# A change to a kernel

A Trainium2 kernel in raw Bass. Each change is traced through the code before it is run; then its result is given, and at the end why.

## The inputs

The reference program's inputs, by name, type and shape:

~~~text
x: float32 [4, 512, 256]
ctx_2048: float32 [4, 1024, 512]
mask_S_fk1: float32 [512]
mask_S_fk0: float32 [512]
L0_xattn_Wq: float32 [256, 1024]
L0_xattn_Wk: float32 [512, 1024]
L0_xattn_Wv: float32 [512, 1024]
L0_xattn_Wo: float32 [1024, 256]
L0_xattn_bo: float32 [256]
L0_xattn_token_indices_A: int32 [2]
L0_xattn_token_indices_B: int32 [2]
L1_xattn_wq: float32 [256, 256]
L1_xattn_wk: float32 [512, 64]
L1_xattn_wv: float32 [512, 64]
L1_xattn_wo: float32 [256, 256]
L1_xattn_norm_w: float32 [256]
L2_xattn_Wq: float32 [256, 1024]
L2_xattn_Wk: float32 [512, 1024]
L2_xattn_Wv: float32 [512, 1024]
L2_xattn_Wo: float32 [1024, 256]
L2_xattn_bo: float32 [256]
L2_xattn_token_indices_A: int32 [2]
L2_xattn_token_indices_B: int32 [2]
L3_xattn_Wq: float32 [256, 1024]
L3_xattn_Wk: float32 [512, 1024]
L3_xattn_Wv: float32 [512, 1024]
L3_xattn_Wo: float32 [1024, 256]
L3_xattn_bo: float32 [256]
L3_xattn_token_indices_A: int32 [2]
L3_xattn_token_indices_B: int32 [2]
~~~

## The kernel

This version passes the check below.

~~~python
from contextlib import ExitStack
import concourse.bass as bass
from concourse import mybir
ALU = mybir.AluOpType
ACT = mybir.ActivationFunctionType
F32 = mybir.dt.float32
F16 = mybir.dt.float16
I32 = mybir.dt.int32
AX_X = mybir.AxisListType.X
P = 128
B, TQ, C = 4, 512, 256
TK, CT = 1024, 512
CQ, CK, KT, QT = C // P, CT // P, TK // P, TQ // P
LAYERS, PAIRS, HD, GD = 4, 8, 64, 16
PER = PAIRS * B
N = LAYERS * PER
GROUPED = 1
WIDE = (0, 2, 3)
HALF = 512
RING = 6
SUPPRESS = 20.0
EPS = 1e-5
WS = 64.0
VS = 16.0
QS = HD ** -0.5 / WS
GQS = GD ** -0.5 / WS
WQ0, WK0, WV0 = 0, CQ * P, (CQ + CK) * P
WCOLS = WV0 + CK * P
BIG = 3.0e38
NONE = 4096
N_CONST = 8
FLAG_LO, FLAG_M, FLAG_GQ, FLAG_GK, FLAG_EPS = range(5)
ADDS = KT - 1
def layer_of(p):
    return p // PER
def pair_of(p):
    return p // B
def batch_of(p):
    return p % B
def first_of_wide(p):
    return 0 <= p < N and p % PER == 0 and layer_of(p) != GROUPED
def rms_batch(s):
    b = s - (GROUPED * PER - 2)
    return b if 0 <= b < B else None
def added(kt):
    return max(kt, 1)
def bank_users():
    users = []
    for s in range(-2, N + 1):
        if 0 <= s - 1 < N:
            users += [("pvb", s - 1), ("sum", s - 1)]
        if rms_batch(s) is not None:
            users.append(("ms", rms_batch(s)))
        if 0 <= s + 1 < N:
            users += [("v0", s + 1), ("v1", s + 1)]
        if 0 <= s + 2 < N:
            users.append(("k0", s + 2))
        if 0 <= s < N:
            users.append(("pva", s))
        if 0 <= s - 1 < N:
            users += [("out0", s - 1), ("out1", s - 1)]
        if 0 <= s + 1 < N:
            users.append(("nm", s + 1))
        if 0 <= s + 2 < N:
            users.append(("k1", s + 2))
            if first_of_wide(s + 2):
                users += [("bias", 8 * WIDE.index(layer_of(s + 2)) + i) for i in range(8)]
            users.append(("q", s + 2))
    return users
def reaches(eng, sem, value):
    if value > 0:
        eng.wait_ge(sem, value)
def build(nc, a, out):
    with ExitStack() as ctx:
        def sb(name, shape, dt):
            return ctx.enter_context(nc.sbuf_tensor(name, shape, dt))
        def sem(name):
            return ctx.enter_context(nc.semaphore(name))
        x32 = sb("x32", [P, CQ, B * TQ], F32)
        xh = sb("xh", [P, CQ, B * TQ], F16)
        xl = sb("xl", [P, CQ, B * TQ], F16)
        ctx_h = sb("ctx_h", [P, B, CK, TK], F16)
        ctx_l = sb("ctx_l", [P, B, CK, TK], F16)
        w_raw = sb("w_raw", [P, WCOLS], F32)
        w_h = sb("w_h", [P, 2, WCOLS], F16)
        w_l = sb("w_l", [P, 2, WCOLS], F16)
        wo_raw = sb("wo_raw", [P, C], F32)
        wo_h = sb("wo_h", [P, C], F16)
        wo_l = sb("wo_l", [P, C], F16)
        k_h = sb("k_h", [P, 3, TK], F16)
        k_l = sb("k_l", [P, 3, TK], F16)
        q_h = sb("q_h", [P, 3, TQ], F16)
        q_l = sb("q_l", [P, 3, TQ], F16)
        ext_q = sb("ext_q", [P, 2, TQ], F16)
        ext_k = sb("ext_k", [P, 2, TK], F16)
        bias_m = sb("bias_m", [P, QT, TK], F16)
        v32 = sb("v32", [P, 2, KT, P], F32)
        pt = sb("pt", [P, RING, 2 * TQ], F32)
        acc = sb("acc", [P, 2, 2 * TQ], F32)
        o_un = sb("o_un", [P, 2, TQ], F32)
        rinv = sb("rinv", [P, TQ], F32)
        o_h = sb("o_h", [P, TQ], F16)
        o_l = sb("o_l", [P, TQ], F16)
        nmx = sb("nmx", [P, 2, QT, 2], F32)
        nm_w = sb("nm_w", [P, QT, 2, HD], F16)
        sq = sb("sq", [P, CQ, TQ], F32)
        v_rms = sb("v_rms", [P, TQ], F32)
        y_rms = sb("y_rms", [P, TQ], F32)
        iota = sb("iota_sb", [P, TK], F16)
        ident = sb("ident_sb", [P, P], F16)
        ones = sb("ones_sb", [P, HD], F32)
        mean = sb("mean_sb", [P, P], F32)
        bias_q = sb("bias_q", [P, TQ], F16)
        flags = sb("flags_sb", [P, 5], F32)
        tok_i = sb("tok_i", [P, 3, 4], I32)
        tok_f = sb("tok_f", [P, 3, 4], F32)
        tok_w = sb("tok_w", [P, 3, 4], F32)
        bo = sb("bo_sb", [P, 3 * CQ], F32)
        norm_w = sb("norm_w_sb", [P, CQ], F32)
        stage = [pt[:, 2 * i:2 * i + 2, :].rearrange("p a n -> p (a n)").rearrange("p (c k) -> p c k", c=CK)
                 for i in range(3)]
        STAGE_OF = (0, 1, 2, 0, 1, 2, 1, 2)
        LAST_IN_STAGE = (3, 6, 7)
        mask_t = sq[:, 0, :]
        t_rms = sq[:, 0, :]
        own_t = sq[:].rearrange("p c t -> p (c t)").bitcast(F16)[:, 0:TK]
        other_t = sq[:].rearrange("p c t -> p (c t)").bitcast(F16)[:, TK:2 * TK]
        ps_st = ctx.enter_context(nc.psum_tensor("ps_st", [P, 2, 2, TQ], F32))
        ps_sm = ctx.enter_context(nc.psum_tensor("ps_sm", [P, 2, HALF], F32))
        ps_j = ctx.enter_context(nc.psum_tensor("ps_j", [P, 2, HALF], F32))
        s_const = sem("s_const")
        s_x_in = [sem(f"s_x_in{b}") for b in range(B)]
        s_ctx_in = [sem(f"s_ctx_in{i}") for i in range(3)]
        s_ctx_h = sem("s_ctx_h")
        s_ctx_l = sem("s_ctx_l")
        s_w_in = sem("s_w_in")
        s_wo_in = sem("s_wo_in")
        s_w_h = sem("s_w_h")
        s_w_l = sem("s_w_l")
        s_wo_h = sem("s_wo_h")
        s_wo_l = sem("s_wo_l")
        s_init = sem("s_init")
        s_ext_k = sem("s_ext_k")
        s_dve = sem("s_dve")
        s_act = sem("s_act")
        s_pool = sem("s_pool")
        s_xs = sem("s_xs")
        s_k = sem("s_k")
        s_k_h = sem("s_k_h")
        s_k_l = sem("s_k_l")
        s_q = sem("s_q")
        s_q_h = sem("s_q_h")
        s_q_l = sem("s_q_l")
        s_v = sem("s_v")
        s_v_sb = sem("s_v_sb")
        s_max_mm = sem("s_max_mm")
        s_max = sem("s_max")
        s_nm16 = sem("s_nm16")
        s_nm = sem("s_nm")
        s_ext_q = sem("s_ext_q")
        s_st = sem("s_st")
        s_exp = sem("s_exp")
        s_acc = sem("s_acc")
        s_pva = sem("s_pva")
        s_pva_sb = sem("s_pva_sb")
        s_pvb = sem("s_pvb")
        s_o_un = sem("s_o_un")
        s_sum = sem("s_sum")
        s_sum_sb = sem("s_sum_sb")
        s_rinv = sem("s_rinv")
        s_o = sem("s_o")
        s_o_h = sem("s_o_h")
        s_o_l = sem("s_o_l")
        s_out = sem("s_out")
        s_x = sem("s_x")
        s_bias = sem("s_bias")
        s_bias_sb = sem("s_bias_sb")
        s_sq = sem("s_sq")
        s_ms = sem("s_ms")
        s_ms_sb = sem("s_ms_sb")
        s_rsqrt = sem("s_rsqrt")
        s_xn = sem("s_xn")
        s_done = sem("s_done")
        order = bank_users()
        place = {user: n for n, user in enumerate(order)}
        def bank(kind, p):
            return ps_j[:, place[kind, p] % 2, :]
        def of_batch(t, b):
            return t[:, :, b * TQ:(b + 1) * TQ]
        block = ctx.enter_context(nc.Block())
        @block.sync
        def _(sp):
            def load_ctx(n):
                b, half = n // 2, n % 2
                if n >= 3:
                    earlier = max(m for m in range(n) if STAGE_OF[m] == STAGE_OF[n])
                    sp.wait_ge(s_ctx_l, earlier + 1)
                sp.dma_start(stage[STAGE_OF[n]], a["ctx_t"].rearrange("b (c p) k -> b p c k", p=P)
                             [b, :, :, half * HALF:(half + 1) * HALF]).then_inc(s_ctx_in[STAGE_OF[n]], 16)
            def load_w(w):
                layer, q = w // PAIRS, w % PAIRS
                reaches(sp, s_w_l, w)
                for col, name, chunks in ((WK0, "wk", CK), (WQ0, "wq", CQ), (WV0, "wv", CK)):
                    sp.dma_start(
                        w_raw[:, col:col + chunks * P].rearrange("p (c n) -> p c n", n=P),
                        a[f"{name}{layer}"].rearrange("(c p) n -> p c n", p=P)[:, :, q * P:(q + 1) * P],
                    ).then_inc(s_w_in, 16)
            def load_wo(w):
                layer, q = w // PAIRS, w % PAIRS
                reaches(sp, s_wo_l, w)
                sp.dma_start(wo_raw[:], a[f"wo{layer}"][q * P:(q + 1) * P, :]).then_inc(s_wo_in, 16)
            load_ctx(0)
            for dst, name in ((flags[:], "flags"), (iota[:], "iota"), (tok_i[:], "tokens"), (mask_t, "masks"),
                              (norm_w[:], "norm_w"), (bo[:], "bo"), (ident[:], "ident")):
                sp.dma_start(dst, a[name]).then_inc(s_const, 16)
            load_w(0)
            load_ctx(1)
            for b in range(B):
                if b == 1:
                    load_ctx(2)
                sp.dma_start(of_batch(x32, b), of_batch(a["x_t"].rearrange("(c p) t -> p c t", p=P), b)
                             ).then_inc(s_x_in[b], 16)
            for n in range(3, 6):
                load_ctx(n)
            load_w(1)
            load_wo(0)
            load_ctx(6)
            load_ctx(7)
            for w in range(1, N // B):
                if w + 1 < N // B:
                    load_w(w + 1)
                load_wo(w)
            for b in range(B):
                sp.wait_ge(s_x, 2 * (N - B + b) + 2)
                sp.dma_start(of_batch(out.rearrange("(c p) t -> p c t", p=P), b), of_batch(x32, b)
                             ).then_inc(s_done, 16)
            sp.wait_ge(s_done, 16 * B)
        @block.gpsimd
        def _(pool):
            G = nc.gpsimd
            chain = [0]
            def link(ins):
                chain[0] += 1
                ins.then_inc(s_pool, 1)
                pool.wait_ge(s_pool, chain[0])
            def split_x(layer, b):
                if layer == 0:
                    pool.wait_ge(s_x_in[b], 16)
                    pool.wait_ge(s_const, 16 * (N_CONST - 1))
                else:
                    done = PER * (layer - 1) + PER - B + b
                    pool.wait_ge(s_x, 2 * done + 2)
                    pool.wait_ge(s_q, done + 1)
                if layer == GROUPED:
                    pool.wait_ge(s_xn, b + 1)
                    src = sq[:]
                else:
                    src = of_batch(x32, b)
                link(G.tensor_scalar(of_batch(xh, b), src, 1.0, None, ALU.mult))
                last = G.tensor_tensor(of_batch(xl, b), src, of_batch(xh, b), ALU.subtract)
                if layer != GROUPED:
                    link(last)
                    w = WIDE.index(layer)
                    for c in range(CQ):
                        xb = x32[:, c, b * TQ:(b + 1) * TQ]
                        last = G.tensor_scalar(xb, xb, bo[:, w * CQ + c:w * CQ + c + 1], None, ALU.add)
                last.then_inc(s_xs, 1)
            def add(p, kt):
                n = KT * p + kt
                total = acc[:, p % 2, :]
                pool.wait_ge(s_exp, n + 1)
                if kt == 1:
                    reaches(pool, s_sum, p - 1)
                    first = pt[:, (n - 1) % RING, :]
                else:
                    pool.wait_ge(s_acc, ADDS * p + kt - 1)
                    first = total
                G.tensor_tensor(total, first, pt[:, n % RING, :], ALU.add).then_inc(s_acc, 1)
            def output_lo(p):
                pool.wait_ge(s_o_h, p + 1)
                reaches(pool, s_out, 2 * p)
                G.tensor_tensor(o_l[:], o_un[:, p % 2, :], o_h[:], ALU.subtract).then_inc(s_o_l, 1)
            for s in range(-2, N + 1):
                if 0 <= s + 2 < N and (s + 2) % PER < B and layer_of(s + 2) != GROUPED:
                    split_x(layer_of(s + 2), batch_of(s + 2))
                if 0 <= s < N:
                    for kt in range(1, 4):
                        add(s, kt)
                if 0 <= s - 1:
                    output_lo(s - 1)
                if rms_batch(s) is not None:
                    split_x(GROUPED, rms_batch(s))
                if 0 <= s < N:
                    for kt in range(4, KT):
                        add(s, kt)
        @block.tensor
        def _(pe):
            MM = nc.tensor.matmul
            filled = [0]
            def take(kind, p):
                n = filled[0]
                assert order[n] == (kind, p), (order[n], kind, p)
                filled[0] += 1
                if n >= 2:
                    before, m = order[n - 2]
                    if before == "pvb":
                        pe.wait_ge(s_o_un, m + 1)
                    elif before == "sum":
                        pe.wait_ge(s_sum_sb, m + 1)
                    elif before == "ms":
                        pe.wait_ge(s_ms_sb, m + 1)
                    elif before in ("v0", "v1"):
                        pe.wait_ge(s_v_sb, 2 * m + 1 + int(before[1]))
                    elif before in ("k0", "k1"):
                        pe.wait_ge(s_k_l, 2 * m + 1 + int(before[1]))
                    elif before == "pva":
                        pe.wait_ge(s_pva_sb, m + 1)
                    elif before in ("out0", "out1"):
                        pe.wait_ge(s_x, 2 * m + 1 + int(before[3]))
                    elif before == "nm":
                        pe.wait_ge(s_ext_q, m + 1)
                    elif before == "bias":
                        pe.wait_ge(s_bias_sb, m + 1)
                    else:
                        pe.wait_ge(s_q_l, m + 1)
                return bank(kind, p)
            def products(dst, pairs):
                n = 3 * len(pairs)
                terms = [t for lh, ll, rh, rl in pairs for t in ((lh, rh), (lh, rl), (ll, rh))]
                for i, (l, r) in enumerate(terms):
                    last = MM(dst, l, r, start=i == 0, stop=i == n - 1)
                return last
            def project_k(p, half):
                b, r = batch_of(p), pair_of(p) % 2
                keys = slice(half * HALF, (half + 1) * HALF)
                pe.wait_ge(s_w_l, pair_of(p) + 1)
                pe.wait_ge(s_ctx_l, 2 * b + half + 1)
                dst = take(f"k{half}", p)
                products(dst, [(w_h[:, r, WK0 + c * P:WK0 + (c + 1) * P], w_l[:, r, WK0 + c * P:WK0 + (c + 1) * P],
                                ctx_h[:, b, c, keys], ctx_l[:, b, c, keys]) for c in range(CK)]).then_inc(s_k, 1)
            def project_q(p):
                b, r = batch_of(p), pair_of(p) % 2
                pe.wait_ge(s_xs, B * layer_of(p) + b + 1)
                dst = take("q", p)
                products(dst, [(w_h[:, r, WQ0 + c * P:WQ0 + (c + 1) * P], w_l[:, r, WQ0 + c * P:WQ0 + (c + 1) * P],
                                of_batch(xh, b)[:, c], of_batch(xl, b)[:, c]) for c in range(CQ)]).then_inc(s_q, 1)
            def project_v(p, half):
                b, r = batch_of(p), pair_of(p) % 2
                dst = take(f"v{half}", p)
                for k in range(4):
                    kt = slice((half * 4 + k) * P, (half * 4 + k + 1) * P)
                    last = products(dst[:, k * P:(k + 1) * P],
                                    [(ctx_h[:, b, c, kt], ctx_l[:, b, c, kt],
                                      w_h[:, r, WV0 + c * P:WV0 + (c + 1) * P],
                                      w_l[:, r, WV0 + c * P:WV0 + (c + 1) * P]) for c in range(CK)])
                last.then_inc(s_v, 1)
            def project_out(p, c):
                pe.wait_ge(s_o_l, p + 1)
                pe.wait_ge(s_wo_l, pair_of(p) + 1)
                dst = take(f"out{c}", p)
                cc = slice(c * P, (c + 1) * P)
                products(dst, [(wo_h[:, cc], wo_l[:, cc], o_h[:], o_l[:])]).then_inc(s_out, 1)
            def maxima(p, u):
                t, half, r = u // 2, u % 2, p % 3
                if layer_of(p) == GROUPED:
                    pe.wait_ge(s_k_l, 2 * p + 1 + half)
                    pe.wait_ge(s_q_l, p + 1)
                else:
                    pe.wait_ge(s_k_h, 2 * p + 1 + half)
                    pe.wait_ge(s_q_h, p + 1)
                reaches(pe, s_max, 8 * p + u)
                for h in range(2):
                    d = slice(h * HD, (h + 1) * HD)
                    last = MM(ps_sm[:, h, :], q_h[d, r, t * P:(t + 1) * P], k_h[d, r, half * HALF:(half + 1) * HALF],
                              start=True, stop=True)
                last.then_inc(s_max_mm, 1)
            def rows_of_maxima(p):
                pe.wait_ge(s_nm16, p + 1)
                dst = take("nm", p)
                for t in range(QT):
                    last = MM(dst[:, t * P:(t + 1) * P], nm_w[:, t].rearrange("p h n -> p (h n)"), ident[:],
                              start=True, stop=True)
                last.then_inc(s_nm, 1)
            def scores(p, i):
                r, layer = p % 3, layer_of(p)
                pe.wait_ge(s_ext_q, p + 1)
                if layer != GROUPED:
                    pe.wait_ge(s_ext_k, 1 + WIDE.index(layer))
                else:
                    pe.wait_ge(s_ext_k, 2)
                reaches(pe, s_exp, KT * p + 2 * i)
                buf = 1 if layer in (1, 2) else 0
                for j in range(4):
                    kt, rows = 2 * i + j % 2, slice(32 * j, 32 * j + 32)
                    MM(ps_st[:, j % 2, j // 2, :], ext_k[rows, buf, kt * P:(kt + 1) * P], ext_q[rows, p % 2, :],
                       start=True, stop=False)
                if i == 0:
                    pe.wait_ge(s_q_l, p + 1)
                    pe.wait_ge(s_k_l, 2 * p + 2)
                for side in range(2):
                    kt = 2 * i + side
                    keys = slice(kt * P, (kt + 1) * P)
                    terms = ((k_h, q_h),) if layer == GROUPED else ((k_h, q_h), (k_h, q_l), (k_l, q_h))
                    for k, q in terms:
                        for h in range(2):
                            d = slice(h * HD, (h + 1) * HD)
                            last = MM(ps_st[:, side, h, :], k[d, r, keys], q[d, r, :], start=False, stop=k is terms[-1][0] and q is terms[-1][1])
                    last.then_inc(s_st, 1)
            def attend(p, part):
                pe.wait_ge(s_exp, KT * p + 4 * part + 4)
                pe.wait_ge(s_v_sb, 2 * p + 1 + part)
                dst = take("pvb" if part else "pva", p)
                for k in range(4):
                    kt = part * 4 + k
                    for h in range(2):
                        last = MM(dst[h * HD:(h + 1) * HD, :], v32[:, p % 2, kt, h * HD:(h + 1) * HD],
                                  pt[:, (KT * p + kt) % RING, h * TQ:(h + 1) * TQ], start=k == 0, stop=k == 3)
                last.then_inc(s_pvb if part else s_pva, 1)
            def sums(p):
                pe.wait_ge(s_acc, ADDS * (p + 1))
                dst = take("sum", p)
                for h in range(2):
                    last = MM(dst[h * HD:(h + 1) * HD, :], ones[:], acc[:, p % 2, h * TQ:(h + 1) * TQ], start=True,
                              stop=True)
                last.then_inc(s_sum, 1)
            def mean_squares(b):
                pe.wait_ge(s_sq, b + 1)
                dst = take("ms", b)
                for c in range(CQ):
                    last = MM(dst, mean[:], sq[:, c, :], start=c == 0, stop=c == CQ - 1)
                last.then_inc(s_ms, 1)
            def bias_matrix(layer):
                w = WIDE.index(layer)
                pe.wait_ge(s_ext_k, w + 1)
                buf = 1 if layer == 2 else 0
                for t in range(QT):
                    for half in range(2):
                        dst = take("bias", 8 * w + 2 * t + half)
                        MM(dst, bias_q[0:32, t * P:(t + 1) * P], ext_k[0:32, buf, half * HALF:(half + 1) * HALF],
                           start=True, stop=True).then_inc(s_bias, 1)
            pe.wait_ge(s_const, 16 * (N_CONST - 1))
            pe.wait_ge(s_init, 1)
            for s in range(-2, N + 1):
                now, nxt, far, past = 0 <= s < N, 0 <= s + 1 < N, 0 <= s + 2 < N, 0 <= s - 1 < N
                if now:
                    scores(s, 0)
                if nxt:
                    maxima(s + 1, 0)
                if past:
                    attend(s - 1, 1)
                if nxt:
                    maxima(s + 1, 1)
                if past:
                    sums(s - 1)
                if rms_batch(s) is not None:
                    mean_squares(rms_batch(s))
                if nxt:
                    project_v(s + 1, 0)
                    maxima(s + 1, 2)
                if now:
                    scores(s, 1)
                if nxt:
                    maxima(s + 1, 3)
                    project_v(s + 1, 1)
                    maxima(s + 1, 4)
                if far:
                    project_k(s + 2, 0)
                if nxt:
                    maxima(s + 1, 5)
                if now:
                    scores(s, 2)
                if nxt:
                    maxima(s + 1, 6)
                if now:
                    attend(s, 0)
                if nxt:
                    maxima(s + 1, 7)
                if past:
                    project_out(s - 1, 0)
                    project_out(s - 1, 1)
                if now:
                    scores(s, 3)
                if nxt:
                    rows_of_maxima(s + 1)
                if far:
                    project_k(s + 2, 1)
                    if first_of_wide(s + 2):
                        bias_matrix(layer_of(s + 2))
                    project_q(s + 2)
        @block.scalar
        def _(act):
            A = nc.scalar.activation
            chain = [0]
            def link(ins):
                chain[0] += 1
                ins.then_inc(s_act, 1)
                act.wait_ge(s_act, chain[0])
            def context_hi(n):
                act.wait_ge(s_ctx_in[STAGE_OF[n]], 16 * (1 + STAGE_OF[:n].count(STAGE_OF[n])))
                keys = slice(n % 2 * HALF, (n % 2 + 1) * HALF)
                A(ctx_h[:, n // 2, :, keys], stage[STAGE_OF[n]], ACT.Copy).then_inc(s_ctx_h, 1)
            def weights_hi(w):
                r = w % 2
                act.wait_ge(s_w_in, 48 * (w + 1))
                if w >= 2:
                    gone = B * (w - 1) - 1
                    act.wait_ge(s_v, 2 * gone + 2)
                    act.wait_ge(s_k, 2 * gone + 2)
                    act.wait_ge(s_q, gone + 1)
                if w // PAIRS == GROUPED:
                    for c in range(CQ):
                        cc = slice(WQ0 + c * P, WQ0 + (c + 1) * P)
                        A(w_h[:, r, cc], w_raw[:, cc], ACT.Copy, scale=norm_w[:, c:c + 1])
                    A(w_h[:, r, WK0:], w_raw[:, WK0:], ACT.Copy, scale=WS).then_inc(s_w_h, 1)
                else:
                    A(w_h[:, r], w_raw[:], ACT.Copy, scale=WS).then_inc(s_w_h, 1)
            def wo_hi(w):
                act.wait_ge(s_wo_in, 16 * (w + 1))
                reaches(act, s_out, 2 * B * w)
                A(wo_h[:], wo_raw[:], ACT.Copy, scale=WS).then_inc(s_wo_h, 1)
            def keys_hi(p, half):
                r, keys = p % 3, slice(half * HALF, (half + 1) * HALF)
                act.wait_ge(s_k, 2 * p + 1 + half)
                reaches(act, s_st, KT * (p - 2))
                if layer_of(p) == GROUPED:
                    A(k_l[:, r, keys], bank(f"k{half}", p), ACT.Copy, scale=flags[:, FLAG_GK:FLAG_GK + 1]
                      ).then_inc(s_k_h, 1)
                else:
                    A(k_h[:, r, keys], bank(f"k{half}", p), ACT.Copy, scale=1 / WS).then_inc(s_k_h, 1)
            def queries_hi(p):
                r = p % 3
                act.wait_ge(s_q, p + 1)
                reaches(act, s_st, KT * (p - 2))
                if layer_of(p) == GROUPED:
                    A(q_l[:, r, :], bank("q", p), ACT.Copy, scale=flags[:, FLAG_GQ:FLAG_GQ + 1]).then_inc(s_q_h, 1)
                else:
                    A(q_h[:, r, :], bank("q", p), ACT.Copy, scale=QS).then_inc(s_q_h, 1)
            def values(p, half):
                act.wait_ge(s_v, 2 * p + 1 + half)
                reaches(act, s_pvb if half else s_pva, p - 1)
                A(v32[:, p % 2, half * 4:half * 4 + 4, :], bank(f"v{half}", p).rearrange("p (k d) -> p k d", k=4),
                  ACT.Copy, scale=VS / WS).then_inc(s_v_sb, 1)
            def exponentials(p, kt):
                n = KT * p + kt
                act.wait_ge(s_st, n + 1)
                if n >= RING:
                    q, k = (n - RING) // KT, (n - RING) % KT
                    act.wait_ge(s_pvb if k >= 4 else s_pva, q + 1)
                    act.wait_ge(s_acc, ADDS * q + added(k))
                else:
                    act.wait_ge(s_ctx_l, LAST_IN_STAGE[n // 2] + 1)
                A(pt[:, n % RING, :], ps_st[:, kt % 2].rearrange("p h q -> p (h q)"), ACT.Exp).then_inc(s_exp, 1)
            def sums_out(p):
                act.wait_ge(s_sum, p + 1)
                reaches(act, s_o, p)
                A(rinv[:], bank("sum", p), ACT.Copy).then_inc(s_sum_sb, 1)
            def first_half_out(p):
                act.wait_ge(s_pva, p + 1)
                reaches(act, s_o_l, p - 1)
                A(o_un[:, p % 2, :], bank("pva", p), ACT.Copy).then_inc(s_pva_sb, 1)
            def output_hi(p):
                act.wait_ge(s_o, p + 1)
                reaches(act, s_out, 2 * p)
                A(o_h[:], o_un[:, p % 2, :], ACT.Copy).then_inc(s_o_h, 1)
            def root_mean_squares(b):
                act.wait_ge(s_ms, b + 1)
                reaches(act, s_xn, b)
                A(v_rms[:], bank("ms", b), ACT.Identity, bias=flags[:, FLAG_EPS:FLAG_EPS + 1]).then_inc(s_ms_sb, 1)
                act.wait_ge(s_ms_sb, b + 1)
                link(A(y_rms[:], v_rms[:], ACT.Ln))
                A(y_rms[:], y_rms[:], ACT.Exp, scale=-0.5).then_inc(s_rsqrt, 1)
            def bias_out(layer):
                w = WIDE.index(layer)
                for t in range(QT):
                    for half in range(2):
                        n = 8 * w + 2 * t + half
                        act.wait_ge(s_bias, n + 1)
                        reaches(act, s_max, 8 * PER * layer)
                        A(bias_m[:, t, half * HALF:(half + 1) * HALF], bank("bias", n), ACT.Copy).then_inc(s_bias_sb, 1)
            act.wait_ge(s_const, 16 * (N_CONST - 1))
            act.wait_ge(s_init, 1)
            context_hi(0)
            weights_hi(0)
            for n in range(1, 4):
                context_hi(n)
            for s in range(-2, N + 1):
                now, nxt, far, past = 0 <= s < N, 0 <= s + 1 < N, 0 <= s + 2 < N, 0 <= s - 1 < N
                if nxt:
                    queries_hi(s + 1)
                if s == -1:
                    for n in range(4, 8):
                        context_hi(n)
                if now:
                    exponentials(s, 0)
                    exponentials(s, 1)
                if past:
                    sums_out(s - 1)
                if rms_batch(s) is not None:
                    root_mean_squares(rms_batch(s))
                if nxt:
                    values(s + 1, 0)
                if now:
                    exponentials(s, 2)
                    exponentials(s, 3)
                if nxt:
                    values(s + 1, 1)
                if past:
                    output_hi(s - 1)
                if far:
                    keys_hi(s + 2, 0)
                if now and s % B == 0 and pair_of(s) + 1 < N // B:
                    weights_hi(pair_of(s) + 1)
                if now:
                    exponentials(s, 4)
                    exponentials(s, 5)
                    first_half_out(s)
                    exponentials(s, 6)
                    exponentials(s, 7)
                    if s % B == 0:
                        wo_hi(pair_of(s))
                if far:
                    keys_hi(s + 2, 1)
                    if first_of_wide(s + 2):
                        bias_out(layer_of(s + 2))
        @block.vector
        def _(dve):
            V = nc.vector
            chain = [0]
            def link(ins):
                chain[0] += 1
                ins.then_inc(s_dve, 1)
                dve.wait_ge(s_dve, chain[0])
            def split_lo(dst, src, scale, hi):
                return V.scalar_tensor_tensor(dst, src, scale, hi, ALU.mult, ALU.subtract)
            def flag(i):
                return flags[:, i:i + 1]
            def context_lo(n):
                dve.wait_ge(s_ctx_h, n + 1)
                keys = slice(n % 2 * HALF, (n % 2 + 1) * HALF)
                V.tensor_tensor(ctx_l[:, n // 2, :, keys], stage[STAGE_OF[n]], ctx_h[:, n // 2, :, keys],
                                ALU.subtract).then_inc(s_ctx_l, 1)
            def weights_lo(w):
                r = w % 2
                dve.wait_ge(s_w_h, w + 1)
                if w // PAIRS == GROUPED:
                    for c in range(CQ):
                        cc = slice(WQ0 + c * P, WQ0 + (c + 1) * P)
                        split_lo(w_l[:, r, cc], w_raw[:, cc], norm_w[:, c:c + 1], w_h[:, r, cc])
                    split_lo(w_l[:, r, WK0:], w_raw[:, WK0:], WS, w_h[:, r, WK0:]).then_inc(s_w_l, 1)
                else:
                    split_lo(w_l[:, r], w_raw[:], WS, w_h[:, r]).then_inc(s_w_l, 1)
            def wo_lo(w):
                dve.wait_ge(s_wo_h, w + 1)
                split_lo(wo_l[:], wo_raw[:], WS, wo_h[:]).then_inc(s_wo_l, 1)
            def token_rows(w):
                buf = 1 if w == 1 else 0
                if w == 1:
                    dve.wait_ge(s_init, 1)
                elif w == 2:
                    dve.wait_ge(s_st, KT * PER)
                    dve.wait_ge(s_bias, 8)
                def equal(i):
                    return tok_f[:, w, i:i + 1]
                V.tensor_scalar(own_t, iota[:], equal(0), None, ALU.is_equal)
                link(V.tensor_scalar(other_t, iota[:], equal(2), None, ALU.is_equal))
                V.scalar_tensor_tensor(own_t, iota[:], equal(1), own_t, ALU.is_equal, ALU.max)
                link(V.scalar_tensor_tensor(other_t, iota[:], equal(3), other_t, ALU.is_equal, ALU.max))
                V.scalar_tensor_tensor(ext_k[:, buf, :], own_t, flag(FLAG_M), other_t, ALU.add, ALU.is_gt
                                       ).then_inc(s_ext_k, 1)
                dve.wait_ge(s_ext_k, w + 1)
            def keys_lo(p, half):
                r, keys = p % 3, slice(half * HALF, (half + 1) * HALF)
                dve.wait_ge(s_k_h, 2 * p + 1 + half)
                to, hi = (k_h, k_l) if layer_of(p) == GROUPED else (k_l, k_h)
                split_lo(to[:, r, keys], bank(f"k{half}", p), 1 / WS, hi[:, r, keys]).then_inc(s_k_l, 1)
            def queries_lo(p):
                r = p % 3
                dve.wait_ge(s_q_h, p + 1)
                if layer_of(p) == GROUPED:
                    split_lo(q_h[:, r, :], bank("q", p), GQS, q_l[:, r, :]).then_inc(s_q_l, 1)
                else:
                    split_lo(q_l[:, r, :], bank("q", p), QS, q_h[:, r, :]).then_inc(s_q_l, 1)
            def maxima(p, u):
                t, half = u // 2, u % 2
                dve.wait_ge(s_max_mm, 8 * p + u + 1)
                if u == 0:
                    reaches(dve, s_nm16, p)
                if layer_of(p) == GROUPED:
                    V.tensor_reduce(nmx[:, half, t, :], ps_sm[:], AX_X, ALU.max, negate=True).then_inc(s_max, 1)
                    return
                dve.wait_ge(s_bias_sb, 8 * WIDE.index(layer_of(p)) + u + 1)
                for h in range(2):
                    last = V.tensor_tensor_reduce(
                        out=ps_sm[:, h, :], in0=ps_sm[:, h, :], in1=bias_m[:, t, half * HALF:(half + 1) * HALF], scale=-1.0,
                        scalar=BIG, op0=ALU.add, op1=ALU.min, accum_out=nmx[:, half, t, h:h + 1])
                last.then_inc(s_max, 1)
            def both_halves(p):
                dve.wait_ge(s_max, 8 * p + 8)
                reaches(dve, s_nm, p)
                first, second = (nmx[:, i].rearrange("p t h -> p (t h)").unsqueeze(2).broadcast_to([P, 2 * QT, HD])
                                 for i in range(2))
                V.tensor_tensor(nm_w[:].rearrange("p t h n -> p (t h) n"), first, second, ALU.min).then_inc(s_nm16, 1)
            def extra_rows(p):
                dve.wait_ge(s_nm, p + 1)
                reaches(dve, s_st, KT * (p - 1))
                dst = ext_q[:, p % 2, :]
                if layer_of(p) == GROUPED:
                    V.tensor_scalar(dst, bank("nm", p), flag(FLAG_M), None, ALU.mult).then_inc(s_ext_q, 1)
                else:
                    V.scalar_tensor_tensor(dst, bank("nm", p), flag(FLAG_M), bias_q[:], ALU.mult, ALU.add
                                           ).then_inc(s_ext_q, 1)
            def second_half(p):
                dve.wait_ge(s_pvb, p + 1)
                dve.wait_ge(s_pva_sb, p + 1)
                o = o_un[:, p % 2, :]
                V.tensor_tensor(o, bank("pvb", p), o, ALU.add).then_inc(s_o_un, 1)
            def reciprocal(p, part):
                dve.wait_ge(s_sum_sb, p + 1)
                r = rinv[:, part * 256:(part + 1) * 256]
                V.reciprocal(r, r).then_inc(s_rinv, 1)
            def normalize(p):
                dve.wait_ge(s_rinv, 2 * p + 2)
                dve.wait_ge(s_o_un, p + 1)
                o = o_un[:, p % 2, :]
                V.tensor_tensor(o, o, rinv[:], ALU.mult).then_inc(s_o, 1)
            def add_out(p, c):
                dve.wait_ge(s_out, 2 * p + c + 1)
                reaches(dve, s_x, 2 * (p - B) + c + 1)
                xs = x32[:, c, batch_of(p) * TQ:(batch_of(p) + 1) * TQ]
                V.scalar_tensor_tensor(xs, bank(f"out{c}", p), 1 / (WS * VS), xs, ALU.mult, ALU.add).then_inc(s_x, 1)
            def squares(b):
                dve.wait_ge(s_x, 2 * (GROUPED * PER - B + b) + 2)
                reaches(dve, s_xs, B * GROUPED + b)
                xb = of_batch(x32, b)
                V.tensor_tensor(sq[:], xb, xb, ALU.mult).then_inc(s_sq, 1)
            def normed(b):
                dve.wait_ge(s_rsqrt, b + 1)
                dve.wait_ge(s_ms, b + 1)
                link(V.tensor_tensor(t_rms, y_rms[:], y_rms[:], ALU.mult))
                link(V.tensor_tensor(t_rms, t_rms, v_rms[:], ALU.mult))
                link(V.tensor_scalar(t_rms, t_rms, -0.5, 1.5, ALU.mult, ALU.add))
                link(V.tensor_tensor(y_rms[:], t_rms, y_rms[:], ALU.mult))
                for c in range(CQ):
                    last = V.tensor_tensor(sq[:, c, :], of_batch(x32, b)[:, c], y_rms[:], ALU.mult)
                last.then_inc(s_xn, 1)
            V.memset(ones[:], 1.0)
            V.memset(mean[:], 1.0 / C)
            dve.wait_ge(s_const, 16 * (N_CONST - 1))
            link(V.tensor_scalar(norm_w[:], norm_w[:], WS, None, ALU.mult))
            link(V.tensor_copy(tok_f[:], tok_i[:]))
            link(V.tensor_scalar(tok_w[:], tok_f[:], 0.0, float(TK), ALU.is_lt, ALU.mult))
            link(V.tensor_tensor(tok_f[:], tok_f[:], tok_w[:], ALU.add))
            link(V.tensor_scalar(mask_t, mask_t, -1.0, 1.0, ALU.mult, ALU.add))
            link(V.tensor_scalar(mask_t, mask_t, -SUPPRESS, None, ALU.mult))
            link(V.tensor_copy(bias_q[:], mask_t))
            link(V.tensor_scalar(sq[:, 1, :], bias_q[:], flag(FLAG_LO), None, ALU.mult))
            V.tensor_tensor(bias_q[:], mask_t, sq[:, 1, :], ALU.subtract).then_inc(s_init, 1)
            context_lo(0)
            weights_lo(0)
            context_lo(1)
            dve.wait_ge(s_init, 1)
            token_rows(0)
            context_lo(2)
            context_lo(3)
            for s in range(-2, N + 1):
                now, nxt, far, past = 0 <= s < N, 0 <= s + 1 < N, 0 <= s + 2 < N, 0 <= s - 1 < N
                if nxt:
                    queries_lo(s + 1)
                if s == -1:
                    for n in range(4, 8):
                        context_lo(n)
                if nxt:
                    maxima(s + 1, 0)
                if past:
                    second_half(s - 1)
                if nxt:
                    maxima(s + 1, 1)
                if past:
                    reciprocal(s - 1, 0)
                if nxt:
                    maxima(s + 1, 2)
                    maxima(s + 1, 3)
                if past:
                    reciprocal(s - 1, 1)
                    normalize(s - 1)
                if rms_batch(s) is not None:
                    normed(rms_batch(s))
                if nxt:
                    maxima(s + 1, 4)
                if far:
                    keys_lo(s + 2, 0)
                if now and s % B == 0 and pair_of(s) + 1 < N // B:
                    weights_lo(pair_of(s) + 1)
                if nxt:
                    for u in range(5, 8):
                        maxima(s + 1, u)
                    both_halves(s + 1)
                if past:
                    add_out(s - 1, 0)
                    add_out(s - 1, 1)
                if nxt:
                    extra_rows(s + 1)
                if now and s % B == 0:
                    wo_lo(pair_of(s))
                if far:
                    keys_lo(s + 2, 1)
                if rms_batch(s + 1) is not None:
                    squares(rms_batch(s + 1))
                if s == 4:
                    token_rows(1)
                if s == 2 * PER - 20:
                    token_rows(2)
def constants(np):
    rows = np.arange(P)
    flags = np.zeros((P, 5), np.float32)
    flags[:, FLAG_LO] = np.isin(rows % 32, (1, 3))
    flags[:, FLAG_M] = rows % 32 == 4
    flags[:, FLAG_GQ] = GQS * (rows % HD // GD >= 2)
    flags[:, FLAG_GK] = (rows % HD // GD % 2 == 1) / WS
    flags[:, FLAG_EPS] = EPS
    iota = np.tile(np.arange(TK, dtype=np.float16), (P, 1))
    return {"ident": np.eye(P, dtype=np.float16), "flags": flags, "iota": iota}
def kernel(**inputs):
    import numpy as np
    import concourse.bacc as bacc
    from concourse.bass_utils import run_bass_kernel_spmd
    def get(name):
        return np.ascontiguousarray(inputs[name])
    arrays = constants(np)
    arrays["x_t"] = np.ascontiguousarray(get("x").reshape(B * TQ, C).T)
    arrays["ctx_t"] = np.ascontiguousarray(get("ctx_2048").transpose(0, 2, 1))
    mask_a, mask_b = get("mask_S_fk1"), get("mask_S_fk0")
    masks = np.ones((P, TQ), np.float32)
    tokens = np.full((P, len(WIDE), 4), NONE, np.int32)
    tok = [(get(f"L{layer}_xattn_token_indices_A"), get(f"L{layer}_xattn_token_indices_B")) for layer in WIDE]
    for quarter in range(4):
        r = 32 * quarter
        masks[r:r + 2], masks[r + 2:r + 4] = mask_a, mask_b
        for i, (tok_a, tok_b) in enumerate(tok):
            tokens[r:r + 2, i, 0:2], tokens[r:r + 2, i, 2:4], tokens[r + 2:r + 4, i, 0:2] = tok_a, tok_b, tok_b
    arrays["masks"], arrays["tokens"] = masks, tokens
    for i, layer in enumerate(WIDE):
        for name in ("Wq", "Wk", "Wv", "Wo"):
            arrays[f"{name.lower()}{layer}"] = get(f"L{layer}_xattn_{name}")
    arrays["bo"] = np.ascontiguousarray(
        np.stack([get(f"L{layer}_xattn_bo") for layer in WIDE]).reshape(len(WIDE) * CQ, P).T)
    heads, groups, blocks = 16, 4, HD // GD
    wq = get("L1_xattn_wq").reshape(C, heads, 1, GD)
    arrays["wq1"] = np.ascontiguousarray(np.repeat(wq, blocks, 2).reshape(C, heads * HD))
    wk = get("L1_xattn_wk").reshape(CT, groups, 1, GD)
    arrays["wk1"] = np.ascontiguousarray(np.repeat(wk, heads // groups * blocks, 2).reshape(CT, heads * HD))
    wv = np.zeros((CT, heads, HD), np.float32)
    wv[:, :, :GD] = np.repeat(get("L1_xattn_wv").reshape(CT, groups, GD), heads // groups, 1)
    arrays["wv1"] = wv.reshape(CT, heads * HD)
    wo = np.zeros((heads, HD, C), np.float32)
    wo[:, :GD] = get("L1_xattn_wo").reshape(heads, GD, C)
    arrays["wo1"] = wo.reshape(heads * HD, C)
    arrays["norm_w"] = np.ascontiguousarray(get("L1_xattn_norm_w").reshape(CQ, P).T)
    nc = bacc.Bacc("TRN2", target_bir_lowering=False, num_devices=1)
    a = {k: nc.dram_tensor(k, v.shape, mybir.dt.from_np(v.dtype), kind="ExternalInput").ap()
         for k, v in arrays.items()}
    out = nc.dram_tensor("out_t", (C, B * TQ), F32, kind="ExternalOutput").ap()
    build(nc, a, out)
    got = run_bass_kernel_spmd(nc, [arrays], core_ids=[0]).results[0]["out_t"]
    return np.ascontiguousarray(got.T).reshape(B, TQ, C)
~~~

## The check

Each version is built for the chip and then run in the instruction-level simulator with its race detector on. The run must end, and the outputs must be finite and agree with the reference within bounds. A version can fail by a data race, a semaphore race, a deadlock, NaN or inf, wrong values, a read of memory that it has not written, or a refusal by the build. The simulator fills memory that was never written with NaN and refuses most reads of bytes that still belong to an earlier tile.

## Change 1, to the kernel above

~~~diff
--- before.py
+++ after.py
@@ -54,18 +54,17 @@
         if 0 <= s + 1 < N:
             users += [("v0", s + 1), ("v1", s + 1)]
         if 0 <= s + 2 < N:
-            users.append(("k0", s + 2))
+            users += [("k0", s + 2), ("q", s + 2)]
         if 0 <= s < N:
             users.append(("pva", s))
         if 0 <= s - 1 < N:
             users += [("out0", s - 1), ("out1", s - 1)]
-        if 0 <= s + 1 < N:
-            users.append(("nm", s + 1))
         if 0 <= s + 2 < N:
             users.append(("k1", s + 2))
             if first_of_wide(s + 2):
                 users += [("bias", 8 * WIDE.index(layer_of(s + 2)) + i) for i in range(8)]
-            users.append(("q", s + 2))
+        if 0 <= s + 1 < N:
+            users.append(("nm", s + 1))
     return users
 def reaches(eng, sem, value):
     if value > 0:
@@ -383,29 +382,33 @@
                 last.then_inc(s_nm, 1)
             def scores(p, i):
                 r, layer = p % 3, layer_of(p)
+                if 0 <= p < N:
+                    reaches(pe, s_exp, KT * p + 2 * i)
+                    if i == 0:
+                        pe.wait_ge(s_q_l, p + 1)
+                        pe.wait_ge(s_k_l, 2 * p + 2)
+                for side in range(2):
+                    if 0 <= p < N:
+                        kt = 2 * i + side
+                        keys = slice(kt * P, (kt + 1) * P)
+                        terms = ((k_h, q_h),) if layer == GROUPED else ((k_h, q_h), (k_h, q_l), (k_l, q_h))
+                        for n, (k, q) in enumerate(terms):
+                            for h in range(2):
+                                d = slice(h * HD, (h + 1) * HD)
+                                MM(ps_st[:, side, h, :], k[d, r, keys], q[d, r, :], start=n == 0, stop=False)
+                    if 0 <= p + 1 < N:
+                        maxima(p + 1, 2 * i + side)
+                if not 0 <= p < N:
+                    return
                 pe.wait_ge(s_ext_q, p + 1)
-                if layer != GROUPED:
-                    pe.wait_ge(s_ext_k, 1 + WIDE.index(layer))
-                else:
-                    pe.wait_ge(s_ext_k, 2)
-                reaches(pe, s_exp, KT * p + 2 * i)
+                pe.wait_ge(s_ext_k, 2 if layer == GROUPED else 1 + WIDE.index(layer))
                 buf = 1 if layer in (1, 2) else 0
                 for j in range(4):
                     kt, rows = 2 * i + j % 2, slice(32 * j, 32 * j + 32)
-                    MM(ps_st[:, j % 2, j // 2, :], ext_k[rows, buf, kt * P:(kt + 1) * P], ext_q[rows, p % 2, :],
-                       start=True, stop=False)
-                if i == 0:
-                    pe.wait_ge(s_q_l, p + 1)
-                    pe.wait_ge(s_k_l, 2 * p + 2)
-                for side in range(2):
-                    kt = 2 * i + side
-                    keys = slice(kt * P, (kt + 1) * P)
-                    terms = ((k_h, q_h),) if layer == GROUPED else ((k_h, q_h), (k_h, q_l), (k_l, q_h))
-                    for k, q in terms:
-                        for h in range(2):
-                            d = slice(h * HD, (h + 1) * HD)
-                            last = MM(ps_st[:, side, h, :], k[d, r, keys], q[d, r, :], start=False, stop=k is terms[-1][0] and q is terms[-1][1])
-                    last.then_inc(s_st, 1)
+                    last = MM(ps_st[:, j % 2, j // 2, :], ext_k[rows, buf, kt * P:(kt + 1) * P], ext_q[rows, p % 2, :],
+                              start=False, stop=True)
+                    if j >= 2:
+                        last.then_inc(s_st, 1)
             def attend(p, part):
                 pe.wait_ge(s_exp, KT * p + 4 * part + 4)
                 pe.wait_ge(s_v_sb, 2 * p + 1 + part)
@@ -442,51 +445,33 @@
             pe.wait_ge(s_init, 1)
             for s in range(-2, N + 1):
                 now, nxt, far, past = 0 <= s < N, 0 <= s + 1 < N, 0 <= s + 2 < N, 0 <= s - 1 < N
-                if now:
-                    scores(s, 0)
-                if nxt:
-                    maxima(s + 1, 0)
+                scores(s, 0)
                 if past:
                     attend(s - 1, 1)
-                if nxt:
-                    maxima(s + 1, 1)
-                if past:
                     sums(s - 1)
                 if rms_batch(s) is not None:
                     mean_squares(rms_batch(s))
                 if nxt:
                     project_v(s + 1, 0)
-                    maxima(s + 1, 2)
-                if now:
-                    scores(s, 1)
-                if nxt:
-                    maxima(s + 1, 3)
+                scores(s, 1)
+                if nxt:
                     project_v(s + 1, 1)
-                    maxima(s + 1, 4)
                 if far:
                     project_k(s + 2, 0)
-                if nxt:
-                    maxima(s + 1, 5)
-                if now:
-                    scores(s, 2)
-                if nxt:
-                    maxima(s + 1, 6)
+                    project_q(s + 2)
+                scores(s, 2)
                 if now:
                     attend(s, 0)
-                if nxt:
-                    maxima(s + 1, 7)
                 if past:
                     project_out(s - 1, 0)
                     project_out(s - 1, 1)
-                if now:
-                    scores(s, 3)
-                if nxt:
-                    rows_of_maxima(s + 1)
+                scores(s, 3)
                 if far:
                     project_k(s + 2, 1)
                     if first_of_wide(s + 2):
                         bias_matrix(layer_of(s + 2))
-                    project_q(s + 2)
+                if nxt:
+                    rows_of_maxima(s + 1)
         @block.scalar
         def _(act):
             A = nc.scalar.activation
@@ -585,8 +570,6 @@
                 context_hi(n)
             for s in range(-2, N + 1):
                 now, nxt, far, past = 0 <= s < N, 0 <= s + 1 < N, 0 <= s + 2 < N, 0 <= s - 1 < N
-                if nxt:
-                    queries_hi(s + 1)
                 if s == -1:
                     for n in range(4, 8):
                         context_hi(n)
@@ -604,10 +587,11 @@
                     exponentials(s, 3)
                 if nxt:
                     values(s + 1, 1)
+                if far:
+                    keys_hi(s + 2, 0)
+                    queries_hi(s + 2)
                 if past:
                     output_hi(s - 1)
-                if far:
-                    keys_hi(s + 2, 0)
                 if now and s % B == 0 and pair_of(s) + 1 < N // B:
                     weights_hi(pair_of(s) + 1)
                 if now:
@@ -764,18 +748,14 @@
             context_lo(3)
             for s in range(-2, N + 1):
                 now, nxt, far, past = 0 <= s < N, 0 <= s + 1 < N, 0 <= s + 2 < N, 0 <= s - 1 < N
-                if nxt:
-                    queries_lo(s + 1)
                 if s == -1:
                     for n in range(4, 8):
                         context_lo(n)
                 if nxt:
                     maxima(s + 1, 0)
+                    maxima(s + 1, 1)
                 if past:
                     second_half(s - 1)
-                if nxt:
-                    maxima(s + 1, 1)
-                if past:
                     reciprocal(s - 1, 0)
                 if nxt:
                     maxima(s + 1, 2)
@@ -785,25 +765,27 @@
                     normalize(s - 1)
                 if rms_batch(s) is not None:
                     normed(rms_batch(s))
-                if nxt:
-                    maxima(s + 1, 4)
                 if far:
                     keys_lo(s + 2, 0)
+                    queries_lo(s + 2)
                 if now and s % B == 0 and pair_of(s) + 1 < N // B:
                     weights_lo(pair_of(s) + 1)
                 if nxt:
-                    for u in range(5, 8):
-                        maxima(s + 1, u)
-                    both_halves(s + 1)
+                    maxima(s + 1, 4)
+                    maxima(s + 1, 5)
                 if past:
                     add_out(s - 1, 0)
                     add_out(s - 1, 1)
                 if nxt:
-                    extra_rows(s + 1)
+                    maxima(s + 1, 6)
+                    maxima(s + 1, 7)
+                    both_halves(s + 1)
                 if now and s % B == 0:
                     wo_lo(pair_of(s))
                 if far:
                     keys_lo(s + 2, 1)
+                if nxt:
+                    extra_rows(s + 1)
                 if rms_batch(s + 1) is not None:
                     squares(rms_batch(s + 1))
                 if s == 4:
~~~

### Trace

1. The diff, hunk by hunk.
- `bank_users`: per trip the order becomes pvb, sum, [ms], v0, v1, k0, q, pva, out0, out1, k1, [bias x8], nm. It alters which of the two `ps_j` banks some users get.
- PE `scores`: the k/q products now open the group in `ps_st`, `maxima(p + 1, 2i)` and `(2i+1)` sit inside, and the `ext_k` x `ext_q` matmuls close it with `stop=True`; `s_st` rises on j = 2 and 3.
- PE loop: `project_q(s + 2)` moves right behind `project_k(s + 2, 0)`, and `rows_of_maxima` goes last.
- ACT loop: `queries_hi(s + 1)` at the top goes. `keys_hi(s + 2, 0)` and `queries_hi(s + 2)` now precede `output_hi(s - 1)`.
- DVE loop: `queries_lo(s + 2)` follows `keys_lo(s + 2, 0)`; maxima 4/5, `add_out`, maxima 6/7, `keys_lo(.,1)`, `extra_rows` are reordered.

2. Does PE's `take` order equal `bank_users`? Trip s takes pvb, sum (after `scores(s,0)`), ms, v0, v1, k0, q, pva, out0, out1, k1, bias, nm. The lists agree, at s = -2 too: k0(0), q(0), k1(0), bias 0..7, with no nm because s + 1 = -1. The assert closes this.

3. Is the `ps_st` accumulation group sound? For side 0, h 0, the n = 0 matmul has start=True over all 512 columns and 128 output partitions. Later products and the ext matmul add. The interleaved maxima write `ps_sm`, another tensor with full banks, so their start=True clears nothing here. The ext j = 2 matmul follows j = 0, so side 0 is complete in both h banks at its increment; j = 3 follows j = 1 for side 1. The Trainium skill's PSUM page says MATMULs start and complete in program order. The row groups match as well: h = 0 uses rows 0-63 with ext rows 0-31 or 32-63, and h = 1 uses rows 64-127 with ext rows 64-95 or 96-127. `reaches(pe, s_exp, KT * p + 2 * i)` still precedes the first overwrite. Closed.

4. Can the earlier write of q overrun a live slot? `queries_hi(s+2)` uses slot (s+2)%3, last used by pair s-1. Its `reaches(act, s_st, KT * (p - 2))` is 8s, which means all scores of pair s-1. Those now end with the ext matmuls, behind every read of `q_h`/`q_l`. The maxima of s-1 are earlier on PE. Closed for `queries_lo` too, through `s_q_h`.

5. First trips. At s = -2, PE does k0(0) with s_w_l >= 1 and s_ctx_l >= 1, then q(0) with s_xs >= 1. Pool's `split_x(0, 0)` is its first work in s = -2 and depends only on loads and constants. k1(0) waits s_k_l >= 1 for its bank, and bias 0 waits s_q_l >= 1; DVE issues `keys_lo`, then `queries_lo`. At s = -1, `scores(-1, i)` issues only maxima of pair 0. DVE order 0..3, keys_lo(1,0), queries_lo(1), 4, 5, 6, 7, both_halves, keys_lo(1,1), extra_rows(0) matches PE. At s = 0, `scores(0,0)` holds maxima(1,0) and (1,1) before the wait s_ext_q >= 1; DVE's `extra_rows(0)` came before its maxima(1,0), so no cycle.

6. A middle trip, s = 5. ACT: exp 0, 1, sums_out(4), values(6,0), exp 2, 3, values(6,1), keys_hi(7,0), queries_hi(7), output_hi(4). PE's project_q(7) needs s_xs >= 4, given by Pool in trip 1, and bank of v1(6), so s_v_sb >= 14, already issued by ACT. Neither depends on output_hi(4). `out1(4)` takes the bank of pva(5) and waits s_pva_sb >= 6, after exp(5,5), whose scores(5,2) already ran. k1(7) waits for add_out(4,0), which DVE reaches after maxima(6,5), issued in scores(5,2). Closed.

7. What feeds `s_xs` when q belongs to a new layer? PER = 8 * 4 = 32. The first pair of GROUPED is p = 32, projected at s = 30. `project_q(32)` does `pe.wait_ge(s_xs, B * layer_of(p) + b + 1)` = 4 + 0 + 1 = 5. Layer 0 gave four increments. The fifth comes only from `split_x(GROUPED, 0)`: the first condition in Pool's loop excludes GROUPED, and rms_batch(30) = 30 - 30 = 0.

8. Where does Pool issue that call? In trip 30: add(30, 1..3), then `output_lo(s - 1)` = output_lo(29), then `split_x(GROUPED, rms_batch(s))`. `output_lo(29)` starts with `pool.wait_ge(s_o_h, p + 1)` = 30. Pool runs these waits in program order, so the fifth `s_xs` needs s_o_h = 30.

9. Who brings `s_o_h` to 30? Only `output_hi(29)` on ACT, in trip 30. ACT's order there is now `values(31, 1)`, `keys_hi(32, 0)`, `queries_hi(32)`, then `output_hi(29)`. `queries_hi(32)` starts with `act.wait_ge(s_q, p + 1)` = 33, and the 33rd `s_q` comes from `project_q(32)` on PE.
The ring is therefore:
- ACT queries_hi(32) waits for s_q = 33 from PE project_q(32);
- PE project_q(32) waits for s_xs = 5 from Pool split_x(GROUPED, 0);
- Pool is held at output_lo(29) for s_o_h = 30;
- ACT output_hi(29) stands behind queries_hi(32).

10. Could any other increment break it? `s_o_h` has one producer and 29 prior increments (pairs 0..28). `s_q` has 32 (pairs 0..31). `s_xs` has 4. No count is ahead. Before the change `queries_hi(32)` stood at the top of ACT's trip 31, behind output_hi(29), so the ring was open.

11. Is s = 30 actually reached? `squares(0)` on DVE at s = 29 waits s_x >= 2 * 28 + 2 = 58, given by add_out(28, 1) in that same trip, earlier. `weights_hi(8)` at s = 28 waits s_q >= 28, met. `mean_squares(0)` and `root_mean_squares(0)` at s = 30 stand before the ring. `normed(0)` needs only s_rsqrt and s_ms. For wide layers 2 and 3 Pool calls split_x first in its trip, so only the GROUPED entry has this ring.

12. Other races before that: `extra_rows(p)` waits s_st >= 8(p-1), which now covers the closing ext matmuls of pair p-2, the last readers of that `ext_q` slot. `nm_w` keeps its s_nm wait, and `nmx` its s_nm16 wait. Nothing earlier fails.

13. Weighing: groups, banks and slots close. The three-engine ring at s = 30 (ACT, PE, Pool) follows from fixed program order and exact counts, so it occurs on every schedule. The forecast is that the run stops making progress at the entry into the grouped layer.

Verdict before the run: it deadlocks (chance of passing: 3 in 100).

### Result

The version deadlocked.

~~~text
DeadlockException: Deadlock detected!
simulate(): machine quiescent with 6 timeline(s) still parked — deadlock:
  Core 0: ACT waits for PE, PE waits for PL, PL waits for ACT.
  Core 0: ACT is stuck at I-42463 (EventSemaphore, just before kernel.py:520): s_q (Sem125) is 32 and must be >= 33. PE I-12815 (Matmult, kernel.py:330) would add 1, but comes 6 instructions after I-12809, where PE is stuck; 95 more instructions would add to it.
  Core 0: PE is stuck at I-12809 (EventSemaphore, just before kernel.py:330): s_xs (Sem121) is 4 and must be >= 5. PL I-1040 (TensorTensor, kernel.py:259) would add 1, but comes 4 instructions after I-1033, where PL is stuck; 11 more instructions would add to it.
  Core 0: PL is stuck at I-1033 (EventSemaphore, just before kernel.py:281): s_o_h (Sem146) is 29 and must be >= 30. ACT I-42467 (Activation, kernel.py:549) would add 1, but comes 3 instructions after I-42463, where ACT is stuck; 98 more instructions would add to it.
  Core 0: DVE is stuck at I-50164 (TensorScalarPtr, kernel.py:618): s_q_h (Sem126) is 32 and must be >= 33. ACT I-42464 (Activation, kernel.py:520) would add 1, but comes 1 instruction after I-42463, where ACT is stuck; 95 more instructions would add to it.
  Core 0: SP is stuck at I-133 (DMACopy, kernel.py:203): s_w_l (Sem113) is 9 and must be >= 10. DVE I-50296 (TensorScalarPtr, kernel.py:618) would add 1, but comes 89 instructions after I-50164, where DVE is stuck; 22 more instructions would add to it.
~~~

## Trying a fix

Step 9 of the trace names the ring. ACT's s_q of 32 against 33 is `queries_hi(32)`, PE's s_xs of 4 against 5 is `project_q(32)`, and PL's s_o_h of 29 against 30 is `output_lo(29)`. The patch puts `output_hi(29)` ahead of ACT's query wait.

~~~diff
--- before.py
+++ after.py
@@ -588,9 +588,9 @@
                 if nxt:
                     values(s + 1, 1)
+                if past:
+                    output_hi(s - 1)
                 if far:
                     keys_hi(s + 2, 0)
                     queries_hi(s + 2)
-                if past:
-                    output_hi(s - 1)
                 if now and s % B == 0 and pair_of(s) + 1 < N // B:
                     weights_hi(pair_of(s) + 1)
~~~

`output_hi(29)` needs `normalize(29)`, which DVE issues before `keys_lo(32, 0)`, and `s_out` from the previous trip. Pool can then pass `output_lo(29)` and, after `normed(0)`, raise `s_xs` to 5 for `project_q(32)`. Batches 1 to 3 repeat this order. No count or bank changes. The remaining risk is a fault after trip 30, at the layer entries for pairs 64 and 96, but their splits stand first in Pool's trips. Chance of passing: 89 in 100.

The patched version passed the check.

The pass confirms that the ring is open and that no later fault was hidden, in the simulator; the patched version was not run on a chip. The patch cures the fault. It gives up one piece of the change: both evacuations stand behind `output_hi(s - 1)` again. Only `queries_hi(s + 2)` depends on `s_xs`, so `keys_hi(s + 2, 0)` could likely stay ahead; no run tested that.

## Why change 1 failed

The deciding rule comes from the code: each engine executes its waits in program order, and no other increment can supply these counts. In the first kernel, ACT ran `output_hi(29)` in trip 30 and `queries_hi(32)` only at the top of trip 31, so Pool could move on. A chip would hang as well, since the cycle holds at any timing; that is not run.

The trace in hindsight. The forecast was right. Steps 7 to 9 decided it, and the counts of step 10 are those that the message shows. The patched version's pass bears out, for the simulator, what steps 2 to 5 and 12 found for the reordered accumulation groups, banks and slots. Step 6 follows the ACT order that the patch takes back; the failing run itself went past that trip. The pass also agrees with step 11: with the patch, layers 2 and 3 bring no second ring.

To carry over. When a projection and its evacuation are moved earlier in a software-pipelined loop, trace the trip where the projection's input comes from a special producer, here the grouped layer's split, and check what stands before that producer on its own engine and before each awaited increment.
